# A change to a kernel

A Trainium2 kernel in raw Bass for eight cores. Each change is traced through the code before it is run; then its result is given, and at the end why.

## The inputs

From the reference program:

~~~python
kernel_name = 'mk_recurrent_d1_jaxref_1024_0d6967'
def setup_inputs(seed: int = 0):
    np.random.seed(seed)
    _w = jnp.asarray
    def _L0_attn_setup():
        import jax, jax.numpy as jnp
        import numpy as np
        import math
        D_MODEL = 1024
        N_HEADS = 16
        D_HEAD = D_MODEL // N_HEADS
        DECAY_MAX = 0.99
        LN_EPS = 1e-05
        def _decay_mask(S):
            i = jnp.arange(S, dtype=jnp.float32)[:, None]
            j = jnp.arange(S, dtype=jnp.float32)[None, :]
            diff = i - j
            return jnp.where(diff >= 0, jnp.power(jnp.float32(DECAY_MAX), diff), 0.0)
        key = jax.random.key(seed)
        ks = jax.random.split(key, 12)
        B, S = (2, 2048)
        x = jax.random.normal(ks[0], (B, S, D_MODEL), dtype=jnp.float32)
        def w(k):
            return jax.random.normal(k, (D_MODEL, D_MODEL), dtype=jnp.float32) * 0.02
        return {'x': x, 'Wq': w(ks[1]), 'bq': jnp.zeros((D_MODEL,), jnp.float32), 'Wk': w(ks[2]), 'bk': jnp.zeros((D_MODEL,), jnp.float32), 'Wv': w(ks[3]), 'bv': jnp.zeros((D_MODEL,), jnp.float32), 'Wg': w(ks[4]), 'bg': jnp.zeros((D_MODEL,), jnp.float32), 'Wo': w(ks[5]), 'bo': jnp.zeros((D_MODEL,), jnp.float32), 'gamma': jnp.ones((D_MODEL,), jnp.float32), 'beta': jnp.zeros((D_MODEL,), jnp.float32)}
    _L0_attn_in = _L0_attn_setup()
    def _L0_ffn_setup():
        import jax, jax.numpy as jnp
        import numpy as np
        N_EMBD = 1024
        N_STATE = 4096
        key = jax.random.key(seed)
        k_x, k_w1, k_b1, k_w2, k_b2 = jax.random.split(key, 5)
        x = jax.random.normal(k_x, (4, 2048, N_EMBD), dtype=jnp.float32)
        w1 = jax.random.normal(k_w1, (N_EMBD, N_STATE), dtype=jnp.float32) * (1.0 / np.sqrt(N_EMBD))
        b1 = jax.random.normal(k_b1, (N_STATE,), dtype=jnp.float32) * 0.02
        w2 = jax.random.normal(k_w2, (N_STATE, N_EMBD), dtype=jnp.float32) * (1.0 / np.sqrt(N_STATE))
        b2 = jax.random.normal(k_b2, (N_EMBD,), dtype=jnp.float32) * 0.02
        return {'x': x, 'w1': w1, 'b1': b1, 'w2': w2, 'b2': b2}
    _L0_ffn_in = _L0_ffn_setup()
    _d = {
        "L0_attn_x": _L0_attn_in["x"],
        "L0_attn_Wq": _L0_attn_in["Wq"],
        "L0_attn_bq": _L0_attn_in["bq"],
        "L0_attn_Wk": _L0_attn_in["Wk"],
        "L0_attn_bk": _L0_attn_in["bk"],
        "L0_attn_Wv": _L0_attn_in["Wv"],
        "L0_attn_bv": _L0_attn_in["bv"],
        "L0_attn_Wg": _L0_attn_in["Wg"],
        "L0_attn_bg": _L0_attn_in["bg"],
        "L0_attn_Wo": _L0_attn_in["Wo"],
        "L0_attn_bo": _L0_attn_in["bo"],
        "L0_attn_gamma": _L0_attn_in["gamma"],
        "L0_attn_beta": _L0_attn_in["beta"],
        "L0_ffn_w1": _L0_ffn_in["w1"],
        "L0_ffn_b1": _L0_ffn_in["b1"],
        "L0_ffn_w2": _L0_ffn_in["w2"],
        "L0_ffn_b2": _L0_ffn_in["b2"],
    }
    _x0 = _d["L0_attn_x"]
    _d["L0_attn_x"] = jax.random.normal(jax.random.fold_in(jax.random.key(seed), 1), (2, 8192, 1024), dtype=_x0.dtype)
    del _x0
    return _d
~~~

## The kernel

This version passes the check below. Parts that the changes do not touch are left out, as marked.

~~~python
import numpy as np
import ml_dtypes
from contextlib import ExitStack
import concourse.bass as bass
import concourse.mybir as mybir
from concourse.bass_utils import run_bass_kernel_spmd
F32 = mybir.dt.float32
BF16 = mybir.dt.bfloat16
I32 = mybir.dt.int32
AF = mybir.ActivationFunctionType
ALU = mybir.AluOpType
D = 0.99
SEG = 2048
PRE = 3072
CH = 128
NC = SEG // CH
NPT = PRE // 128
NPP = NPT // 2
TS = 10
NSL = 8
DM = 1024
NDM = DM // 128
NH, DH = 16, 64
NP = NH // 2
DFF = 4096
NDH = DFF // 128
EPS = 1e-5
MAGIC = 0x5f3759df
D128 = float(D ** 128)
NGF = 4
UN = [(q, 0, 512) for q in range(2 * NC - 1)] + [(2 * NC - 1, b0, w) for b0, w in
                                                 ((0, 256), (256, 128), (384, 128))]
UG = [0, 8, 16, 24, 34]
C_SQ, C_SUM, C_KD, C_EPS, C_BQ, C_BK, C_B1, C_MH, C_TRI, C_ID = 0, 26, 27, 28, 29, 37, 45, 77, 78, 206
C_IS = C_ID + 64
NCC = C_IS + NPT + 2
def build_nc():
    nc = bass.Bass("TRN2", target_bir_lowering=False, dynamic_dma_scratch_size=8192)
    xseg = nc.dram_tensor("xseg", [128, NC * DM], F32, kind="ExternalInput")
    cxp = nc.dram_tensor("cxp", [128, NCC + NPT * DM], F32, kind="ExternalInput")
    xpre = cxp[:, NCC:NCC + NPT * DM]
    Wq = nc.dram_tensor("Wq", [128, NDM * DM], F32, kind="ExternalInput")
    Wk = nc.dram_tensor("Wk", [128, NDM * DM], F32, kind="ExternalInput")
    Wv = nc.dram_tensor("Wv", [128, NDM * DM], F32, kind="ExternalInput")
    Wg = nc.dram_tensor("Wg", [128, NDM * DM], F32, kind="ExternalInput")
    Wo = nc.dram_tensor("Wo", [128, NDM * DM], F32, kind="ExternalInput")
    w1 = nc.dram_tensor("w1", [128, NDH * DM], F32, kind="ExternalInput")
    w2 = nc.dram_tensor("w2", [128, NDH * DM], F32, kind="ExternalInput")
    bkv = nc.dram_tensor("bkv", [128, 2 * DM], F32, kind="ExternalInput")
    bgb = nc.dram_tensor("bgb", [128, 3 * DM], F32, kind="ExternalInput")
    bob = nc.dram_tensor("bob", [128, DM], F32, kind="ExternalInput")
    b2b = nc.dram_tensor("b2b", [128, DM], F32, kind="ExternalInput")
    out = nc.dram_tensor("out", [SEG, DM], F32, kind="ExternalOutput")
    s_scr = nc.dram_tensor("s_scr", [SEG, DM], F32, kind="Internal")
    w1b = nc.dram_tensor("w1b", [128, 24 * DM], BF16, kind="Internal")
    w2b = nc.dram_tensor("w2b", [128, NDH * DM], BF16, kind="Internal")
    st = ExitStack()
    def SB(name, shape, dtype):
        return st.enter_context(nc.sbuf_tensor(name, shape, dtype))
    def PS(name, n):
        return st.enter_context(nc.psum_tensor(name, [128, n], F32))
    def SEM(name):
        return st.enter_context(nc.semaphore(name))
    WW = SB("WW", [128, 41056], BF16)
    W3 = WW[:, 0:24576]
    WGO = WW[:, 24576:40960]
    WXH = WW[:, 16384:16384 + 1028 * NPT].rearrange("p (j n) -> p j n", n=1028)
    W1A = SB("W1A", [128, 8192], BF16)
    xnT = SB("xnT", [128, 16384], BF16)
    AB = SB("AB", [128, 16384], BF16)
    CHB = SB("CHB", [128, 2 * NCC + 16384], BF16)
    cS = CHB[:, 0:2 * NCC].bitcast(F32)
    HB = CHB[:, 2 * NCC:2 * NCC + 16384]
    EB = SB("EB", [128, 5120], F32)
# ... lines 75 to 88 left out
    tri4 = cS[:, C_TRI:C_TRI + 128].unsqueeze(1).broadcast_to([128, 4, 128])
    def Wv_(dm, c0, n): return W3[:, 1024 * dm + c0:1024 * dm + c0 + n]
    def Wk_(dm, c0, n): return W3[:, 8192 + 1024 * dm + c0:8192 + 1024 * dm + c0 + n]
    def Wq_(dm, c0, n): return W3[:, 16384 + 1024 * dm + c0:16384 + 1024 * dm + c0 + n]
    def Wg_(dm, c0, n): return WGO[:, 1024 * dm + c0:1024 * dm + c0 + n]
    def Wo_(dm, c0, n): return WGO[:, 8192 + 1024 * dm + c0:8192 + 1024 * dm + c0 + n]
    def XH(j, c0, n):
        return WW[:, 16384 + 1028 * j + c0:16384 + 1028 * j + c0 + n]
    def MS(at, c0, n): return W1A[:, 1024 * at + c0:1024 * at + c0 + n]
    def w1_(k, dm):
        if k < 8:
            return W1A[:, 1024 * k + 128 * dm:1024 * k + 128 * dm + 128]
        return W3[:, 1024 * (k - 8) + 128 * dm:1024 * (k - 8) + 128 * dm + 128]
    def w2_(lt, c0, n):
        if lt < 16:
            return WGO[:, 1024 * lt + c0:1024 * lt + c0 + n]
        return AB[:, 1024 * (lt - 16) + c0:1024 * (lt - 16) + c0 + n]
    def xnT_(dm, t0, n):
        return xnT[:, 2048 * dm + t0:2048 * dm + t0 + n]
# ... lines 108 to 116 left out
    GG = AB[:, 14336:16384].bitcast(F32)
    xg = [HB[:, 4096:6144].bitcast(F32), HB[:, 6144:8192].bitcast(F32)]
    bkd = HB[:, 8192:9216]
    bvB = HB[:, 9216:10240]
    bgS = HB[:, 10240:12288].bitcast(F32)
    gmS = HB[:, 12288:14336].bitcast(F32)
    btS = HB[:, 14336:16384].bitcast(F32)
    tS = EB[:, 0:1024]
    sstg = [EB[:, 1024:2048], AB[:, 12288:14336].bitcast(F32)]
    As = EB[:, 2048:2560].bitcast(BF16)
    AsT = EB[:, 2560:3072].bitcast(BF16)
    AsT3 = AsT.rearrange("p (d n) -> p d n", n=128)
    S = EB[:, 3072:3584]
    S3 = S.rearrange("p (h n) -> p h n", n=64)
    Sbd = EB[:, 3584:4096].bitcast(BF16)
    Sbd3 = Sbd.rearrange("p (h n) -> p h n", n=128)
    boS = EB[:, 4096:5120]
    xpb = ([HB[:, 0:4096].bitcast(F32), HB[:, 4096:8192].bitcast(F32)]
           + [AB[:, 4096 * k:4096 * k + 4096].bitcast(F32) for k in range(4)]
           + [EB[:, 0:2048], EB[:, 2048:4096]]
           + [xnT[:, 4096 * k:4096 * k + 4096].bitcast(F32) for k in range(4)])
    TP = [AB[:, 10240 + 1024 * k:11264 + 1024 * k] for k in range(6)] + [
        EB[:, 0:512].bitcast(BF16), EB[:, 512:1024].bitcast(BF16)]
    zS = sstg[0]
    mB = As
    PX = AB[:, 0:1540].bitcast(F32)
    b2S = EB[:, 3072:4096]
    zF = [EB[:, 0:512], EB[:, 512:1024]]
    thF = [EB[:, 2048:2560], EB[:, 2560:3072]]
    sF = [EB[:, 4096:4608], EB[:, 4608:5120]]
    xF = [EB[:, 1024:1536], EB[:, 1536:2048]]
    ring = [PS("ring%d" % k, 512) for k in range(4)]
    psc = PS("psc", 1024)
    pR = PS("pR", 1024)
    ringb = [k[:, :].bitcast(BF16) for k in ring]
    bank = [ring[0][:, :], ring[1][:, :], ring[2][:, :], ring[3][:, :],
            psc[:, 0:512], psc[:, 512:1024], pR[:, 0:512], pR[:, 512:1024]]
    (U_K0, U_K1, U_TE, U_TO, U_G0, U_G1, U_V0, U_V1, U_Q0, U_Q1, U_KT, U_O0, U_O1) = range(13)
    def slot(i, u):
        return (13 * i + u) % 4
    def hslot(k):
        return (13 * NC + (k + 6 if k < 2 else k + 7 if k < 3 else k + 9 if k < 6
                           else k + 10 if k < 7 else k + 12)) % 4
    l_bkv, l_bg, l_bo = SEM("bkv_in"), SEM("bgb_in"), SEM("bo_in")
    l_b2 = SEM("b2_in")
    l_xt1 = [SEM("xpre_tile%d_in" % k) for k in range(NSL)]
    l_xp = [SEM("xpre_pair%d_in" % k) for k in range(NSL // 2, NPP)]
    l_xs = [SEM("xseg0_in"), SEM("xseg1_in")]
    l_wv, l_wk, l_wq, l_wg, l_wo = (SEM("wv_in"), SEM("wk_in"), SEM("wq_in"), SEM("wg_in"),
                                    SEM("wo_in"))
    l_w1a, l_w1c, l_w2c = SEM("w1a_in"), SEM("w1_cast"), SEM("w2_cast")
    l_w1r, l_w2g, l_w2o, l_w2h = SEM("w1r_in"), SEM("w2g_in"), SEM("w2o_in"), SEM("w2h_in")
    l_ss = [SEM("s0_stored"), SEM("s1_stored")]
    l_x = [SEM("x0_in"), SEM("x1_in")]
    l_s = [SEM("s0_in"), SEM("s1_in")]
    l_out = [SEM("out0_stored"), SEM("out1_stored")]
    p_x = SEM("m37_begun")
    p_m = SEM("m_summed")
    p_tr = SEM("m_transposed")
    p_z = SEM("z_summed")
    p_tp = SEM("tp_summed")
    p_s0 = SEM("s0_summed")
    p_k, p_v, p_q, p_g = SEM("k_summed"), SEM("v_summed"), SEM("q_summed"), SEM("g_summed")
    p_o = SEM("o_summed")
    p_sc, p_pv = SEM("scores_summed"), SEM("retained_summed")
    p_su = SEM("su_summed")
    p_kt, p_xt, p_at = SEM("k_transposed"), SEM("xn_transposed"), SEM("as_transposed")
    p_h, p_y = SEM("h_summed"), SEM("y_summed")
    d_ch = SEM("dve_chain")
    d_ve = SEM("variances")
    d_ln = SEM("xseg_stats")
    d_cb = SEM("cb_ready")
    d_pe = SEM("dve_prefix_evicted")
    d_zs, d_tp = SEM("z_ready"), SEM("tp_evicted")
    d_bk = SEM("bkd_ready")
    d_k, d_v, d_g = SEM("k_ready"), SEM("v_ready"), SEM("g_evicted")
    d_m = SEM("masked")
    d_su = SEM("state_ready")
    d_t, d_as = SEM("centred"), SEM("as_ready")
    d_z, d_u, d_w, d_o = SEM("z_evicted"), SEM("u_step"), SEM("w_step"), SEM("out_ready")
    a_xh = SEM("prefix_tiles")
    a_px = SEM("m37_kept")
    a_pe = SEM("act_prefix_evicted")
    a_xn, a_xt, a_at = SEM("xn_ready"), SEM("xnT_ready"), SEM("asT_ready")
    a_q, a_kt, a_sb, a_sig, a_o = (SEM("q_ready"), SEM("kt_ready"), SEM("sbd_ready"),
                                   SEM("sigmoid_ready"), SEM("o_evicted"))
    a_h, a_th = SEM("gelu_ready"), SEM("tanh_ready")
    g_nw = SEM("scale_step")
    g_xs = SEM("prefix_scales")
    g_ms, g_mb = SEM("zeroed"), SEM("mb_ready")
    g_gg, g_gb, g_s = SEM("gg_ready"), SEM("gb_ready"), SEM("s_ready")
    def sp_prog(e):
        e.dma_start(out=CHB[:, 0:2 * NCC + 2048].bitcast(F32), in_=cxp[:, 0:NCC + 1024]
                    ).then_inc(l_xt1[0], 16)
        for j in range(1, NSL):
            e.dma_start(out=xpb[j // 2][:, 1024 * (j % 2):1024 * (j % 2) + 1024],
                        in_=xpre[:, 1024 * j:1024 * j + 1024]).then_inc(l_xt1[j], 16)
        for pr in range(NSL // 2, NPP):
            e.dma_start(out=xpb[pr], in_=xpre[:, 2048 * pr:2048 * pr + 2048]
                        ).then_inc(l_xp[pr - NSL // 2], 16)
        def x_chunk(c):
            e.dma_start(out=xg[c % 2], in_=xseg[:, 1024 * c:1024 * c + 1024]
                        ).then_inc(l_xs[c % 2], 16)
        e.wait_ge(a_xh, 4)
        e.wait_ge(l_wv, 16)
        x_chunk(0)
        x_chunk(1)
        e.wait_ge(a_xn, 1)
        x_chunk(2)
        for i in range(NC + 2):
            if i + 3 < NC:
                e.wait_ge(a_xn, i + 2)
                x_chunk(i + 3)
            if i == NC - 1:
                e.wait_ge(p_q, 2 * NC)
                e.wait_ge(l_w1c, 16 * 6)
                e.dma_start(out=W3[:, :], in_=w1b[:, :]).then_inc(l_w1r, 16)
            if i == NC:
                e.wait_ge(p_g, 2 * NC)
                e.wait_ge(l_w2c, 16 * 8)
                e.dma_start(out=WGO[:, 0:8192], in_=w2b[:, 0:8192]).then_inc(l_w2g, 16)
            if i >= 2:
                o = i - 2
                e.wait_ge(g_s, o + 1)
                e.dma_start(out=s_scr[128 * o:128 * o + 128, :], in_=sstg[o % 2]).then_inc(l_ss[o % 2], 16)
        e.wait_ge(d_as, NC)
        e.wait_ge(p_pv, 4 * NC)
        e.wait_ge(l_ss[1], 8 * NC)
        e.dma_start(out=AB[:, :], in_=w2b[:, 16384:32768]).then_inc(l_w2h, 16)
        e.wait_ge(p_o, 2 * NC)
        e.dma_start(out=WGO[:, 8192:16384], in_=w2b[:, 8192:16384]).then_inc(l_w2o, 16)
        e.wait_ge(a_sb, 2 * NC)
        e.dma_start(out=b2S, in_=b2b[:, :]).then_inc(l_b2, 16)
        e.wait_ge(l_ss[0], 8 * NC)
        def again(q):
            n, c0 = q // 2, 512 * (q % 2)
            e.dma_start(out=xF[q % 2], in_=xseg[:, 1024 * n + c0:1024 * n + c0 + 512]
                        ).then_inc(l_x[q % 2], 16)
            e.dma_start(out=sF[q % 2], in_=s_scr[128 * n:128 * n + 128, c0:c0 + 512]
                        ).then_inc(l_s[q % 2], 16)
        again(0)
        again(1)
        for u, (q, b0, w) in enumerate(UN):
            n, c0 = q // 2, 512 * (q % 2) + b0
            e.wait_ge(d_o, u + 1)
            e.dma_start(out=out[128 * n:128 * n + 128, c0:c0 + w], in_=zF[q % 2][:, b0:b0 + w]
                        ).then_inc(l_out[q % 2], 16)
            if q + 2 < 2 * NC:
                again(q + 2)
        e.wait_ge(l_out[0], 16 * NC)
        e.wait_ge(l_out[1], 16 * (NC + 2))
    def pool_prog(e):
        e.wait_ge(l_xt1[0], 16)
        def scale(j):
            e.wait_ge(d_ve, j + 1)
            e.tensor_scalar(rs[:, j:j + 1], mvp[:, 2 * j + 1:2 * j + 2], EPS,
                            cS[:, C_IS + j:C_IS + j + 1], ALU.add, ALU.mult).then_inc(g_nw, 1)
            e.wait_ge(g_nw, 2 * j + 1)
            e.tensor_tensor(scA[:, j:j + 1], rs[:, j:j + 1], cS[:, C_MH:C_MH + 1],
                            ALU.pow).then_inc(g_nw, 1)
            e.wait_ge(g_nw, 2 * j + 2)
            e.tensor_scalar(biA[:, j:j + 1], mvp[:, 2 * j:2 * j + 1], -1.0, scA[:, j:j + 1],
                            ALU.mult, ALU.mult).then_inc(g_xs, 1)
        for j in range(NPT):
            scale(j)
            if j == NPT - 7:
                e.dma_start(out=W3[:, 0:8192], in_=Wv[:, :]).then_inc(l_wv, 16)
        e.dma_start(out=HB[:, 8192:10240], in_=bkv[:, :]).then_inc(l_bkv, 16)
        e.dma_start(out=W3[:, 8192:16384], in_=Wk[:, :]).then_inc(l_wk, 16)
        e.wait_ge(a_xh, 16)
        e.memset(Sbd, 0.0).then_inc(g_ms, 1)
        e.wait_ge(g_ms, 1)
        e.wait_ge(p_m, 8)
        e.wait_ge(d_pe, 6)
        e.wait_ge(a_pe, 4)
        e.tensor_copy(mB.rearrange("p (d n) -> p d n", n=128),
                      mcol[:, :].unsqueeze(2).broadcast_to([128, NDM, 128])).then_inc(g_mb, 1)
        e.dma_start(out=W3[:, 16384:24576], in_=Wq[:, :]).then_inc(l_wq, 16)
        e.dma_start(out=WGO[:, 0:8192], in_=Wg[:, :]).then_inc(l_wg, 16)
        e.dma_start(out=HB[:, 10240:16384].bitcast(F32), in_=bgb[:, :]).then_inc(l_bg, 16)
        e.dma_start(out=WGO[:, 8192:16384], in_=Wo[:, :]).then_inc(l_wo, 16)
        e.dma_start(out=boS, in_=bob[:, :]).then_inc(l_bo, 16)
        scale(NPT)
        scale(NPT + 1)
        e.wait_ge(p_tp, 8)
        e.dma_start(out=W1A[:, :], in_=w1[:, 0:8192]).then_inc(l_w1a, 16)
        e.wait_ge(l_bg, 16)
        e.wait_ge(g_ms, 1)
        for i in range(1, NC + 2):
            a, o = i - 1, i - 2
            if a < NC:
                e.wait_ge(a_sig, 2 * a + 2)
                if a >= 1:
                    e.wait_ge(d_t, a)
                    e.wait_ge(g_gb, a)
                if o >= 1:
                    e.wait_ge(g_s, o)
                e.tensor_tensor(GG, Gb, gmS, ALU.mult).then_inc(g_gg, 1)
                e.wait_ge(g_gg, a + 1)
                e.tensor_tensor(Gb, Gb, btS, ALU.mult).then_inc(g_gb, 1)
            if 1 <= i <= 6:
                k = i - 1
                e.dma_start(out=w1b[:, 4096 * k:4096 * k + 4096],
                            in_=w1[:, 8192 + 4096 * k:12288 + 4096 * k]).then_inc(l_w1c, 16)
            elif i <= 14:
                k = i - 7
                e.dma_start(out=w2b[:, 4096 * k:4096 * k + 4096],
# ... lines 324 to 326 left out
                e.wait_ge(g_gb, min(a + 1, NC))
                if o == 0:
                    e.wait_ge(l_bo, 16)
                e.tensor_tensor(sstg[o % 2], sstg[o % 2], boS, ALU.add).then_inc(g_s, 1)
    def dve_prog(v):
        nch = [0]
        def step(ins):
            nch[0] += 1
            ins.then_inc(d_ch, 1)
        def after_step():
            v.wait_ge(d_ch, nch[0])
        def bn(src, k):
            step(v.bn_stats(bnst[:, 12 * k:12 * k + 6], src[:, 0:512]))
            step(v.bn_stats(bnst[:, 12 * k + 6:12 * k + 12], src[:, 512:1024]))
            after_step()
            step(v.bn_aggr(mv[:, 2 * k:2 * k + 2], bnst[:, 12 * k:12 * k + 12]))
        def rsqrt(cs):
            after_step()
            step(v.tensor_scalar(nY.bitcast(I32)[:, cs], vE.bitcast(I32)[:, cs], 1, -1,
                                 ALU.logical_shift_right, ALU.bitwise_xor))
            after_step()
            step(v.tensor_scalar(nY.bitcast(I32)[:, cs], nY.bitcast(I32)[:, cs], MAGIC + 1,
                                 None, ALU.add))
            for _ in range(2):
                after_step()
                step(v.tensor_tensor(nT[:, cs], nY[:, cs], nY[:, cs], ALU.mult))
                after_step()
                step(v.scalar_tensor_tensor(nT[:, cs], nT[:, cs], -0.5, vE[:, cs],
                                            ALU.mult, ALU.mult))
                after_step()
                step(v.scalar_tensor_tensor(nY[:, cs], nT[:, cs], 1.5, nY[:, cs],
                                            ALU.add, ALU.mult))
            after_step()
        v.memset(zz[:, :], 0.0).then_inc(d_zz, 1)
        v.memset(warm[:, :], 1.0).then_inc(d_wm, 1)
        def stats(j):
            k = j % 4
            if j >= NPT:
                v.wait_ge(l_xs[j - NPT], 16)
                src = xg[j - NPT]
            else:
                if j < NSL:
                    v.wait_ge(l_xt1[j], 16)
                elif j % 2 == 0:
                    v.wait_ge(l_xp[(j - NSL) // 2], 16)
                src = xpb[j // 2][:, 1024 * (j % 2):1024 * (j % 2) + 1024]
            step(v.bn_stats(bnst[:, 12 * k:12 * k + 6], src[:, 0:512]))
            step(v.bn_stats(bnst[:, 12 * k + 6:12 * k + 12], src[:, 512:1024]))
            after_step()
            v.bn_aggr(mvp[:, 2 * j:2 * j + 2], bnst[:, 12 * k:12 * k + 12]).then_inc(d_ve, 1)
        for j in range(NPT):
            stats(j)
            if j == 0:
                v.wait_ge(l_xt1[0], 16)
                v.tensor_copy(WXH[:, :, 1024:1025], cS[:, C_SQ:C_SQ + NPT].unsqueeze(2)
                              ).then_inc(d_cb, 1)
        v.wait_ge(p_m, 1)
        v.tensor_copy(MS(0, 0, 512), bank[0]).then_inc(d_pe, 1)
        v.wait_ge(p_m, 2)
        v.tensor_copy(MS(1, 128, 448), bank[2][:, 0:448])
        v.tensor_copy(MS(4, 512, 64), bank[2][:, 448:512]).then_inc(d_pe, 1)
        v.wait_ge(p_m, 5)
        v.tensor_copy(MS(5, 640, 384), bank[6][:, 0:384])
        v.tensor_copy(mcol[:, 5:6], bank[6][:, 384:385])
        v.tensor_copy(MS(6, 768, 126), bank[6][:, 385:511]).then_inc(d_pe, 1)
        v.wait_ge(p_m, 6)
        v.tensor_copy(MS(2, 256, 380), bank[4][:, 0:380])
        v.tensor_copy(MS(6, 894, 130), bank[4][:, 380:510])
        v.tensor_copy(mcol[:, 6:7], bank[4][:, 510:511]).then_inc(d_pe, 1)
        v.wait_ge(p_m, 8)
        v.wait_ge(a_px, 2)
        v.tensor_tensor(MS(7, 896, 128), bank[1][:, 321:449], PX[:, 641:769], ALU.add)
        v.tensor_tensor(MS(3, 704, 320), bank[1][:, 0:320], PX[:, 320:640], ALU.add
                        ).then_inc(d_pe, 1)
        v.tensor_tensor(mcol[:, 3:4], bank[1][:, 320:321], PX[:, 640:641], ALU.add)
        v.tensor_tensor(mcol[:, 7:8], bank[1][:, 449:450], PX[:, 769:770], ALU.add)
        v.tensor_tensor(MS(3, 384, 320), bank[0][:, 0:320], PX[:, 0:320], ALU.add
# ... lines 404 to 439 left out
        psc3 = psc[:, :].rearrange("p (h n) -> p h n", n=128)
        def K(c):
            for ns in range(2):
                v.wait_ge(p_k, 2 * c + ns + 1)
                if c == 0:
                    v.wait_ge(d_bk, 1)
                if c >= 2:
                    v.wait_ge(p_su, 2 * (c - 1))
                v.scalar_tensor_tensor(Kt[c % 2][:, 512 * ns:512 * ns + 512],
                                       ring[slot(c, U_K0 + ns)][:, :], cS[:, C_KD:C_KD + 1],
                                       bkd[:, 512 * ns:512 * ns + 512], ALU.mult, ALU.add
                                       ).then_inc(d_k, 1)
        def V(c, ns):
            v.wait_ge(p_v, 2 * c + ns + 1)
            if c >= 2:
                v.wait_ge(p_su, 2 * (c - 1))
            v.tensor_tensor(Vb[c % 2][:, 512 * ns:512 * ns + 512], ring[slot(c, U_V0 + ns)][:, :],
                            bvB[:, 512 * ns:512 * ns + 512], ALU.add).then_inc(d_v, 1)
        def G(c, ns):
            if ns == 0 and c >= 1:
                v.wait_ge(d_as, c)
            v.wait_ge(p_g, 2 * c + ns + 1)
            if c == 0:
                v.wait_ge(l_bg, 16)
            v.tensor_tensor(Gb[:, 512 * ns:512 * ns + 512], ring[slot(c + 1, U_G0 + ns)][:, :],
                            bgS[:, 512 * ns:512 * ns + 512], ALU.add).then_inc(d_g, 1)
        def mask(a, b):
            v.wait_ge(p_sc, 4 * a + b + 1)
            if a >= 1:
                v.wait_ge(p_pv, 4 * (a - 1) + b + 1)
            v.tensor_tensor(Pb[b].rearrange("p (h n) -> p h n", n=128),
                            [psc, pR][b // 2][:, 512 * (b % 2):512 * (b % 2) + 512].rearrange(
                                "p (h n) -> p h n", n=128),
                            tri4, ALU.mult).then_inc(d_m, 1)
        def r_stats(a, ns):
            v.wait_ge(p_pv, 4 * a + 2 * ns + 2)
            step(v.bn_stats(bnst[:, 108 + 6 * ns:114 + 6 * ns], psc[:, 512 * ns:512 * ns + 512]))
        def x_stats(c):
            v.wait_ge(l_xs[c % 2], 16 * (c // 2 + 1))
            bn(xg[c % 2], 8)
            after_step()
            step(v.tensor_scalar(vE[:, 8:9], mv[:, 17:18], EPS, None, ALU.add))
        def x_scale(c):
            cs = slice(NPT + c, NPT + c + 1)
            step(v.tensor_copy(scA[:, cs], nY[:, 8:9]))
            v.scalar_tensor_tensor(biA[:, cs], mv[:, 16:17], -1.0, nY[:, 8:9],
                                   ALU.mult, ALU.mult).then_inc(d_ln, 1)
        def r_scale(k):
            after_step()
            step(v.bn_aggr(mv[:, 18:20], bnst[:, 108:120]))
            after_step()
            step(v.tensor_tensor(vE[:, 9:10], mv[:, 19:20], cS[:, C_EPS:C_EPS + 1], ALU.add))
            rsqrt(slice(k, 10))
        def state(a):
            for hh in range(2):
                r0 = 64 * hh
                v.wait_ge(p_su, 2 * a + 2)
                v.wait_ge(a_sb, 2 * a + 2)
                v.scalar_tensor_tensor(S3[r0:r0 + 64], S3[r0:r0 + 64], D128,
                                       pR3[r0:r0 + 64, :, r0:r0 + 64], ALU.mult, ALU.add
                                       ).then_inc(d_su, 1)
        def late(a):
            v.wait_ge(g_gg, a + 1)
            v.scalar_tensor_tensor(tS, psc[:, :], mv[:, 18:19], GG, ALU.subtract, ALU.mult
                                   ).then_inc(d_t, 1)
            v.wait_ge(d_t, a + 1)
            v.wait_ge(g_gb, a + 1)
            if a >= 1:
                v.wait_ge(p_at, a)
            v.scalar_tensor_tensor(As, tS, nY[:, 9:10], Gb, ALU.mult, ALU.add
                                   ).then_inc(d_as, 1)
        K(0)
        v.wait_ge(p_s0, 1)
        after_step()
        for hh in range(2):
            r0 = 64 * hh
            v.tensor_tensor(S3[r0:r0 + 64], S3[r0:r0 + 64], psc3[r0:r0 + 64, :, r0:r0 + 64],
                            ALU.add).then_inc(d_su, 1)
        V(0, 0)
        V(0, 1)
        x_stats(2)
        rsqrt(slice(8, 9))
        x_scale(2)
        for i in range(1, NC + 1):
            a = i - 1
            if i < NC:
                K(i)
            for b in range(4):
                mask(a, b)
            G(a, 0)
            G(a, 1)
            if i < NC:
                V(i, 0)
            r_stats(a, 0)
            r_stats(a, 1)
            if i < NC:
                V(i, 1)
                state(a)
            if i + 2 < NC:
                x_stats(i + 2)
                r_scale(8)
                x_scale(i + 2)
            else:
                r_scale(9)
            late(a)
        v.wait_ge(l_b2, 16)
        for u, (q, b0, w) in enumerate(UN):
            z, th, sq, xq = [k[q % 2][:, b0:b0 + w] for k in (zF, thF, sF, xF)]
            c0 = 512 * (q % 2) + b0
            v.wait_ge(p_y, u + 1)
            if q >= 2:
                v.wait_ge(l_out[q % 2], 16 * (q // 2))
            v.tensor_tensor(z, bank[4 + u % 4][:, 0:w], b2S[:, c0:c0 + w], ALU.add).then_inc(d_z, 1)
            v.wait_ge(d_z, u + 1)
            v.wait_ge(l_s[q % 2], 16 * (q // 2 + 1))
            v.scalar_tensor_tensor(sq, z, 0.5, sq, ALU.mult, ALU.mult).then_inc(d_w, 1)
            v.wait_ge(d_w, u + 1)
            v.wait_ge(a_th, u + 1)
            v.scalar_tensor_tensor(th, th, 1.0, sq, ALU.add, ALU.mult).then_inc(d_u, 1)
            v.wait_ge(d_u, u + 1)
            v.wait_ge(l_x[q % 2], 16 * (q // 2 + 1))
            v.tensor_tensor(z, th, xq, ALU.add).then_inc(d_o, 1)
    def act_prog(a):
        def xnorm(c):
            if c < 2:
                a.wait_ge(g_xs, NPT + 2)
            else:
                a.wait_ge(d_ln, c - 1)
            if c >= 1:
                a.wait_ge(p_xt, c)
            a.activation(xnb, xg[c % 2], AF.Identity, bias=biA[:, NPT + c:NPT + c + 1],
                         scale=scA[:, NPT + c:NPT + c + 1]).then_inc(a_xn, 1)
        def xT(c):
            a.wait_ge(p_xt, c + 1)
            a.copy(xnT3[:, :, 128 * c:128 * c + 128],
                   ringb[slot(0, U_TO) if c else 0].rearrange("p (d n) -> p d n", n=128)
                   ).then_inc(a_xt, 1)
        def Q(c, half):
            a.wait_ge(p_q, 2 * c + half + 1)
            if c >= 2:
                a.wait_ge(p_pv, 4 * (c - 1))
            for f in range(4 * half, 4 * half + 4):
                k = a.activation(Qb[c % 2][:, 128 * f:128 * f + 128],
                                 ring[slot(c, [U_Q0, U_Q1][half])]
                                 [:, 128 * (f % 4):128 * (f % 4) + 128],
                                 AF.Identity, bias=cS[:, C_BQ + f:C_BQ + f + 1])
            k.then_inc(a_q, 1)
        def KT(c):
            a.wait_ge(p_kt, c + 1)
            if c >= 1:
                a.wait_ge(p_sc, 4 * c)
            a.copy(KTb, ringb[slot(c, U_KT if c else U_TE)]).then_inc(a_kt, 1)
        def sbd(c):
            a.wait_ge(d_su, 2 * c + 2)
            if c == 0:
                a.wait_ge(g_ms, 1)
            else:
                a.wait_ge(p_pv, 4 * c)
            for hh in range(2):
                r0 = 64 * hh
                a.activation(Sbd3[r0:r0 + 64, :, r0:r0 + 64], S3[r0:r0 + 64], AF.Copy,
                             scale=D128).then_inc(a_sb, 1)
        def sig(c):
            for ns in range(2):
                a.wait_ge(d_g, 2 * c + ns + 1)
                g = Gb[:, 512 * ns:512 * ns + 512]
                a.activation(g, g, AF.Sigmoid).then_inc(a_sig, 1)
        def turned(i):
            halves = [ringb[slot(i, U_TE)], ringb[slot(i, U_TO)]]
            if i + 1 < NC:
                a.wait_ge(p_xt, i + 2)
            if i >= 2:
                a.wait_ge(p_at, i - 1)
                if i >= 3:
                    a.wait_ge(p_o, 2 * (i - 2))
                for h in range(2):
                    k = a.copy(AsT3[:, :, 64 * h:64 * h + 64],
                               halves[h][:, 0:512].rearrange("p (d n) -> p d n", n=64))
                k.then_inc(a_at, 1)
            if i + 1 < NC:
                for h in range(2):
                    t0 = 128 * (i + 1) + 64 * h
                    k = a.copy(xnT3[:, :, t0:t0 + 64],
                               halves[h][:, 512:1024].rearrange("p (d n) -> p d n", n=64))
                k.then_inc(a_xt, 1)
        def asT(o, k):
            a.wait_ge(p_at, o + 1)
            if o >= 1:
                a.wait_ge(p_o, 2 * o)
            a.copy(AsT, ringb[k]).then_inc(a_at, 1)
        def O(o, ns, k):
            a.wait_ge(p_o, 2 * o + ns + 1)
            if o >= 2 and ns == 0:
                a.wait_ge(l_ss[o % 2], 16 * (o // 2))
            a.copy(sstg[o % 2][:, 512 * ns:512 * ns + 512], ring[k][:, :]).then_inc(a_o, 1)
        def gelu(g, lt):
            k = 32 * g + lt
            a.wait_ge(p_h, k + 1)
            if lt == 0 and g >= 1:
                a.wait_ge(p_y, 8 * g)
            if k == 8:
                a.wait_ge(d_g, 2 * NC)
                a.wait_ge(g_gb, NC)
            a.activation(HB[:, 512 * lt:512 * lt + 512], ring[hslot(k)][:, :], AF.Gelu,
                         bias=cS[:, C_B1 + lt:C_B1 + lt + 1]).then_inc(a_h, 1)
        a.wait_ge(d_wm, 1)
        a.activation(warm[:, :], warm[:, :], AF.Sigmoid)
        for j in range(NPT):
            a.wait_ge(g_xs, j + 1)
            a.activation(XH(j, 0, 1024),
                         xpb[j // 2][:, 1024 * (j % 2):1024 * (j % 2) + 1024],
                         AF.Identity, bias=biA[:, j:j + 1], scale=scA[:, j:j + 1]
                         ).then_inc(a_xh, 1)
            if j == TS + 1:
                a.wait_ge(p_x, 1)
                a.copy(PX[:, 0:320], bank[0][:, 0:320]).then_inc(a_px, 1)
                a.copy(PX[:, 320:770], bank[1][:, 0:450]).then_inc(a_px, 1)
        a.wait_ge(p_m, 1)
        a.copy(MS(0, 512, 512), bank[1]).then_inc(a_pe, 1)
        a.wait_ge(p_m, 3)
        a.copy(mcol[:, 1:2], bank[3][:, 448:449])
        a.copy(mcol[:, 0:1], bank[3][:, 449:450])
        a.copy(MS(1, 576, 448), bank[3][:, 0:448]).then_inc(a_pe, 1)
        a.wait_ge(p_m, 4)
        a.copy(mcol[:, 4:5], bank[7][:, 448:449])
        a.copy(MS(4, 576, 448), bank[7][:, 0:448]).then_inc(a_pe, 1)
        a.wait_ge(p_m, 7)
        a.copy(mcol[:, 2:3], bank[5][:, 388:389])
        a.copy(MS(2, 636, 388), bank[5][:, 0:388]).then_inc(a_pe, 1)
        a.wait_ge(p_tr, 2)
        a.copy(MS3[:, 2:8, 128:256],
               bank[7].bitcast(BF16)[:, 0:768].rearrange("p (b n) -> p b n", n=128)
               ).then_inc(a_pe, 1)
        a.wait_ge(p_tr, 6)
        a.copy(MS(7, 768, 128), bank[3].bitcast(BF16)[:, 640:768])
        a.copy(MS3[:, 5:8, 512:640],
               bank[3].bitcast(BF16)[:, 0:384].rearrange("p (b n) -> p b n", n=128)
               ).then_inc(a_pe, 1)
        a.copy(MS3[:, 6:8, 640:768],
               bank[3].bitcast(BF16)[:, 384:640].rearrange("p (b n) -> p b n", n=128)
               ).then_inc(a_pe, 1)
        xnorm(0)
        xT(0)
        xnorm(1)
        KT(0)
        xT(1)
        Q(0, 0)
        Q(0, 1)
        sbd(0)
        xnorm(2)
        for i in range(1, NC):
            o = i - 2
            turned(i)
            sig(i - 1)
            Q(i, 0)
            Q(i, 1)
            KT(i)
            if o >= 0:
                O(o, 0, slot(i, U_O0))
                O(o, 1, slot(i, U_O1))
            sbd(i)
            if i + 2 < NC:
                xnorm(i + 2)
        sig(NC - 1)
        gelu(0, 0)
        gelu(0, 1)
        asT(NC - 2, slot(NC, 8))
        gelu(0, 2)
        O(NC - 2, 0, slot(NC, 10))
        O(NC - 2, 1, slot(NC, 11))
        gelu(0, 3)
        gelu(0, 4)
        gelu(0, 5)
        asT(NC - 1, slot(NC, 15))
        gelu(0, 6)
        O(NC - 1, 0, slot(NC, 17))
        O(NC - 1, 1, slot(NC, 18))
        gelu(0, 7)
        for lt in range(8, NDH):
            gelu(0, lt)
        for g in range(NGF):
            if g >= 1:
                for lt in range(NDH):
                    gelu(g, lt)
            for u in range(UG[g], UG[g + 1]):
                q, b0, w = UN[u]
                a.wait_ge(d_z, u + 1)
                if u >= 2:
# ... lines 728 to 730 left out
    def pe_prog(t):
        def mm(o, l, r, start, stop):
            return t.matmul(o, l, r, start=start, stop=stop, skip_group_check=True)
# ... lines 734 to 736 left out
        def row0(j, s0, s1):
            mm(bank[0], XH(j, 0, 128), XH(j, 0, 512), s0, s1)
            return mm(bank[1], XH(j, 0, 128), XH(j, 512, 512), s0, s1)
        def rows37(j, s0, s1):
            mm(bank[0][:, 0:320], XH(j, 384, 128), XH(j, 384, 320), s0, s1)
            mm(bank[1][:, 0:321], XH(j, 384, 128), XH(j, 704, 321), s0, s1)
            return mm(bank[1][:, 321:450], XH(j, 896, 128), XH(j, 896, 129), False, s1)
        t.wait_ge(d_cb, 1)
        for j in range(NPT):
            t.wait_ge(a_xh, j + 1)
            s0, s1 = j == 0, j == NPT - 1
            if j < TS:
                i = rows37(j, s0, j == TS - 1)
                if j == TS - 1:
                    i.then_inc(p_x, 1)
            elif j > TS + 1:
                k1 = row0(j, False, s1)
            mm(bank[2][:, 0:448], XH(j, 128, 128), XH(j, 128, 448), s0, s1)
# ... lines 755 to 762 left out
            k7 = mm(bank[5][:, 0:389], XH(j, 256, 128), XH(j, 636, 389), s0, s1)
            if j == TS + 1:
                t.wait_ge(a_px, 2)
                for jj in range(TS + 2):
                    row0(jj, jj == 0, False)
            if s1:
                for k in (k1, k2, k3, k4, k5, k6, k7):
                    k.then_inc(p_m, 1)
        def turn(at, bk, k0):
            for k, bt in enumerate(range(at + 1, NDM)):
                i = t.transpose(bank[bk].bitcast(BF16)[:, 128 * (k0 + k):128 * (k0 + k) + 128],
                                MS(at, 128 * bt, 128), ident)
            i.then_inc(p_tr, 1)
        t.wait_ge(d_pe, 1)
        t.wait_ge(a_pe, 1)
        for j in range(TS, NPT):
            i = rows37(j, j == TS, j == NPT - 1)
        i.then_inc(p_m, 1)
        t.wait_ge(d_pe, 4)
# ... lines 782 to 788 left out
        def z():
            t.wait_ge(g_mb, 1)
            for ns in range(2):
                for at in range(NDM):
                    i = mm(bank[ns], mB[:, 128 * at:128 * at + 128], Wv_(at, 512 * ns, 512),
                           at == 0, at == NDM - 1)
                i.then_inc(p_z, 1)
        def xT(c):
            t.wait_ge(a_xn, c + 1)
            if c == 0:
                t.wait_ge(d_zs, 2)
            k = ringb[slot(0, U_TO) if c else 0]
            for dm in range(NDM):
                i = t.transpose(k[:, 128 * dm:128 * dm + 128], xnb[:, 128 * dm:128 * dm + 128],
                                ident)
            i.then_inc(p_xt, 1)
        for n in range(NDM):
            at = 7 - n
            if n == 0:
                t.wait_ge(l_wv, 16)
            if n == 1:
                t.wait_ge(d_pe, 8)
                turn(3, 2, 0)
                t.wait_ge(a_pe, 7)
            if n >= 2:
                t.wait_ge(d_tp, n - 1)
            if n == 4:
                t.wait_ge(d_pe, 9)
            for bt in ((0, 1, 2, 4, 5, 6, 3, 7) if n == 0 else range(NDM)):
                if n == 0 and bt == 3:
                    t.wait_ge(d_pe, 5)
                for ns in range(2):
                    i = mm([psc, pR][n % 2][:, 512 * ns:512 * ns + 512],
                           MS(bt, 128 * at, 128), Wv_(bt, 512 * ns, 512),
                           bt == 0, bt == NDM - 1)
            i.then_inc(p_tp, 1)
            if n == 1:
                z()
            if n == 5:
                xT(0)
        def K(c):
            t.wait_ge(a_xt, c + 1)
            for ns in range(2):
                if c == 0:
                    t.wait_ge(l_wk, 16)
                elif ns == 0:
                    t.wait_ge(a_q, 2 * c)
                elif c == 1:
                    t.wait_ge(d_v, 1)
                else:
                    t.wait_ge(a_kt, c)
                for dm in range(NDM):
                    i = mm(ring[slot(c, U_K0 + ns)][:, :], xnT_(dm, 128 * c, 128),
                           Wk_(dm, 512 * ns, 512), dm == 0, dm == NDM - 1)
                i.then_inc(p_k, 1)
        def V(c, ns):
            if c == 0:
                t.wait_ge([a_kt, a_xt][ns], 1 + ns)
            else:
                if c + 1 < NC:
                    t.wait_ge(a_xt, c + 2)
                if c >= 2:
                    t.wait_ge(a_at, c - 1)
            for dm in range(NDM):
                i = mm(ring[slot(c, U_V0 + ns)][:, :], xnT_(dm, 128 * c, 128),
                       Wv_(dm, 512 * ns, 512), dm == 0, dm == NDM - 1)
            i.then_inc(p_v, 1)
        def Q(c, half):
            if c == 0:
                t.wait_ge(l_wq, 16)
                t.wait_ge(d_k, half + 1)
            else:
                t.wait_ge(d_g, 2 * c - 1 + half)
            for f in range(4 * half, 4 * half + 4):
                for dm in range(NDM):
                    i = mm(ring[slot(c, [U_Q0, U_Q1][half])]
                           [:, 128 * (f % 4):128 * (f % 4) + 128],
                           Wq_(dm, 128 * f, 128), xnT_(dm, 128 * c, 128), dm == 0, dm == NDM - 1)
            i.then_inc(p_q, 1)
        def G(c, ns):
            if c + 1 < NC:
                t.wait_ge(d_k, 2 * c + 3 + ns)
            for dm in range(NDM):
                i = mm(ring[slot(c + 1, U_G0 + ns)][:, :], xnT_(dm, 128 * c, 128),
                       Wg_(dm, 512 * ns, 512), dm == 0, dm == NDM - 1)
            i.then_inc(p_g, 1)
        def KT(c):
            t.wait_ge(d_k, 2 * c + 2)
            if c >= 1:
                t.wait_ge(d_v, 2 * c + 1)
            k = ringb[slot(c, U_KT if c else U_TE)]
            for hp in range(NP):
                i = t.transpose(k[:, 128 * hp:128 * hp + 128],
                                Kt[c % 2][:, 128 * hp:128 * hp + 128], ident)
            i.then_inc(p_kt, 1)
# ... lines 884 to 897 left out
        def retained(a):
            t.wait_ge(a_sb, 2 * a + 2)
            t.wait_ge(d_v, 2 * a + 2)
            for b in range(4):
                t.wait_ge(d_m, 4 * a + b + 1)
                if b % 2 == 0:
                    for hp in range(2 * b, 2 * b + 4):
                        mm(psc[:, 128 * hp:128 * hp + 128], Qb[a % 2][:, 128 * hp:128 * hp + 128],
                           Sbd[:, 128 * hp:128 * hp + 128], hp % 4 == 0, False)
                for k in range(4):
                    h = 8 * (b // 2) + 2 * k + b % 2
                    i = mm(psc[:, 64 * h:64 * h + 64], Pb[b][:, 128 * k:128 * k + 128],
                           Vb[a % 2][:, 64 * h:64 * h + 64], False, True)
                i.then_inc(p_pv, 1)
        def su(a):
            t.wait_ge(d_m, 4 * a + 4)
            for hp in range(NP):
                i = mm(pR[:, 128 * hp:128 * hp + 128], Kt[a % 2][:, 128 * hp:128 * hp + 128],
                       Vb[a % 2][:, 128 * hp:128 * hp + 128], True, True)
                if hp % 4 == 3:
                    i.then_inc(p_su, 1)
        def asT(o, k):
            t.wait_ge(d_as, o + 1)
            for dm in range(NDM):
                i = t.transpose(ringb[k][:, 128 * dm:128 * dm + 128],
                                As[:, 128 * dm:128 * dm + 128], ident)
            i.then_inc(p_at, 1)
# ... lines 925 to 937 left out
                    t.transpose(te[:, c1:c1 + 64], src[0:64, 128 * dm:128 * dm + 128],
                                ident[0:64, 0:64])
                    k = t.transpose(to[:, c1:c1 + 64], src[64:128, 128 * dm:128 * dm + 128],
                                    ident[64:128, 64:128])
                k.then_inc(done, 1)
        def O(o, ns, k):
            t.wait_ge(a_at, o + 1)
            if o == 0:
                t.wait_ge(l_wo, 16)
            for dm in range(NDM):
                i = mm(ring[k][:, :], AsT[:, 128 * dm:128 * dm + 128], Wo_(dm, 512 * ns, 512),
                       dm == 0, dm == NDM - 1)
            i.then_inc(p_o, 1)
        t.wait_ge(d_zs, 2)
        K(0)
        t.wait_ge(d_tp, 8)
        for hp in range(NP):
            for at in range(NDM):
                i = mm(psc[:, 128 * hp:128 * hp + 128], Wk_(at, 128 * hp, 128),
                       TP[at][:, 128 * hp:128 * hp + 128], at == 0, at == NDM - 1)
        i.then_inc(p_s0, 1)
        KT(0)
        xT(1)
        Q(0, 0)
        Q(0, 1)
        V(0, 0)
        V(0, 1)
        t.wait_ge(l_wg, 16)
        for i in range(1, NC):
            a, o = i - 1, i - 2
            K(i)
            scores(a)
            turns(i)
            G(a, 0)
            G(a, 1)
            V(i, 0)
            retained(a)
            su(a)
            V(i, 1)
            Q(i, 0)
            Q(i, 1)
            KT(i)
            if o >= 0:
                t.wait_ge(d_v, 2 * i + 2)
                O(o, 0, slot(i, U_O0))
                t.wait_ge(a_q, 2 * i + 1)
                O(o, 1, slot(i, U_O1))
        def H(g, lt):
            for dm in range(NDM):
                i = mm(ring[hslot(32 * g + lt)][:, :], w1_(lt, dm), xnT_(dm, 512 * g, 512),
                       dm == 0, dm == NDM - 1)
            i.then_inc(p_h, 1)
        a = NC - 1
        scores(a)
        t.wait_ge(a_q, 2 * NC)
        G(a, 0)
        t.wait_ge(a_kt, NC)
        G(a, 1)
        retained(a)
        t.wait_ge(l_w1a, 16)
        t.wait_ge(a_o, 2 * NC - 5)
        H(0, 0)
        t.wait_ge(a_o, 2 * NC - 4)
        H(0, 1)
        t.wait_ge(d_g, 2 * NC)
        asT(NC - 2, slot(NC, 8))
        H(0, 2)
        t.wait_ge(a_h, 1)
        O(NC - 2, 0, slot(NC, 10))
        t.wait_ge(a_h, 2)
        O(NC - 2, 1, slot(NC, 11))
        t.wait_ge(a_at, NC - 1)
        H(0, 3)
        t.wait_ge(a_h, 3)
        H(0, 4)
        t.wait_ge(a_o, 2 * NC - 3)
        H(0, 5)
        t.wait_ge(a_o, 2 * NC - 2)
        asT(NC - 1, slot(NC, 15))
        t.wait_ge(a_h, 4)
# ... lines 1018 to 1036 left out
        for g in range(NGF):
# ... lines 1038 to 1046 left out
            for u in range(UG[g], UG[g + 1]):
# ... lines 1048 to 1051 left out
                for lt in range(NDH):
                    if u == UG[g]:
                        t.wait_ge(a_h, 32 * g + lt + 1)
                    i = mm(bank[4 + u % 4][:, 0:w],
                           HB[:, 512 * lt + 128 * it:512 * lt + 128 * it + 128],
                           w2_(lt, c0, w), lt == 0, lt == NDH - 1)
                i.then_inc(p_y, 1)
# ... lines 1059 to 1066 left out
def _pm(a, nt, n):
    return np.ascontiguousarray(
        np.asarray(a, np.float32).reshape(nt, 128, n)
        .transpose(1, 0, 2).reshape(128, nt * n))
def _host_consts():
    j = np.arange(128, dtype=np.float64)
    kd = D ** (128 - j)
    tri = (np.arange(128)[None, :] >= np.arange(128)[:, None]).astype(np.float32)
    ident = np.eye(128, dtype=ml_dtypes.bfloat16).view(np.float32)
    return kd[:, None], EPS * 64.0 * kd[:, None] ** 2, tri, ident
def shared_inputs(inputs):
    f32 = np.float32
    def rows(*vs):
        v = np.concatenate([np.asarray(v, f32).reshape(-1) for v in vs])
        return np.ascontiguousarray(np.broadcast_to(v[None, :], (128, v.size)))
    w1 = np.asarray(inputs["L0_ffn_w1"], f32).reshape(NDM, 128, NDH, 128)
    return dict(
        Wq=_pm(inputs["L0_attn_Wq"], NDM, DM),
        Wk=_pm(inputs["L0_attn_Wk"], NDM, DM),
        Wv=_pm(inputs["L0_attn_Wv"], NDM, DM),
        Wg=_pm(inputs["L0_attn_Wg"], NDM, DM),
# ... lines 1088 to 1094 left out
def core_inputs(inputs, core, shared=None):
# ... lines 1096 to 1098 left out
    t0 = SEG * seg
    xseg = np.ascontiguousarray(x[b, t0:t0 + SEG], f32)
    xpre = np.zeros((PRE, DM), f32)
    lo = max(0, t0 - PRE)
# ... lines 1103 to 1108 left out
    def colT(v, nt):
        return np.asarray(v, f32).reshape(nt, 128).T
# ... lines 1111 to 1118 left out
    m = dict(shared if shared is not None else shared_inputs(inputs))
    m.update(xseg=_pm(xseg, NC, DM),
             cxp=np.ascontiguousarray(np.concatenate([cst, _pm(xpre, NPT, DM)], axis=1), dtype=f32))
    return m
def kernel(**inputs):
    shared = shared_inputs(inputs)
    in_maps = [core_inputs(inputs, core, shared) for core in range(8)]
    nc = build_nc()
    res = run_bass_kernel_spmd(nc, in_maps, core_ids=list(range(8)))
    shards = [res.results[i]["out"] for i in range(8)]
    full = np.concatenate(shards, axis=0).reshape(2, 8192, 1024)
    return np.ascontiguousarray(full.astype(np.float32))
if __name__ == "__main__":
# ... lines 1132 to 1134 left out
    }
    for nm in ["Wq", "Wk", "Wv", "Wg", "Wo"]:
        ins["L0_attn_" + nm] = (rng.standard_normal((1024, 1024)) * 0.02).astype(np.float32)
    for nm in ["bq", "bk", "bv", "bg", "bo", "gamma", "beta"]:
# ... lines 1139 to 1147 left out
~~~

## The check

Each version is built for the chip and then run in the instruction-level simulator with its race detector on. The run must end, and the outputs must be finite and agree with the reference within bounds. A version can fail by a data race, a semaphore race, a deadlock, NaN or inf, wrong values, a read of memory that it has not written, or a refusal by the build. The simulator fills memory that was never written with NaN and refuses most reads of bytes that still belong to an earlier tile.

## Change 1, to the kernel above

~~~diff
--- before.py
+++ after.py
@@ -16,7 +16,7 @@
 NC = SEG // CH
 NPT = PRE // 128
 NPP = NPT // 2
-TS = 10
+TS = 6
 NSL = 8
 DM = 1024
 NDM = DM // 128
@@ -162,6 +162,7 @@
     l_xt1 = [SEM("xpre_tile%d_in" % k) for k in range(NSL)]
     l_xp = [SEM("xpre_pair%d_in" % k) for k in range(NSL // 2, NPP)]
     l_xs = [SEM("xseg0_in"), SEM("xseg1_in")]
+    l_x01 = SEM("xseg_first_in")
     l_wv, l_wk, l_wq, l_wg, l_wo = (SEM("wv_in"), SEM("wk_in"), SEM("wq_in"), SEM("wg_in"),
                                     SEM("wo_in"))
     l_w1a, l_w1c, l_w2c = SEM("w1a_in"), SEM("w1_cast"), SEM("w2_cast")
@@ -219,8 +220,7 @@
                         ).then_inc(l_xs[c % 2], 16)
         e.wait_ge(a_xh, 4)
         e.wait_ge(l_wv, 16)
-        x_chunk(0)
-        x_chunk(1)
+        e.dma_start(out=HB[:, 4096:8192].bitcast(F32), in_=xseg[:, 0:2048]).then_inc(l_x01, 16)
         e.wait_ge(a_xn, 1)
         x_chunk(2)
         for i in range(NC + 2):
@@ -282,7 +282,9 @@
             if j == NPT - 7:
                 e.dma_start(out=W3[:, 0:8192], in_=Wv[:, :]).then_inc(l_wv, 16)
         e.dma_start(out=HB[:, 8192:10240], in_=bkv[:, :]).then_inc(l_bkv, 16)
-        e.dma_start(out=W3[:, 8192:16384], in_=Wk[:, :]).then_inc(l_wk, 16)
+        for h in range(2):
+            e.dma_start(out=W3[:, 8192 + 4096 * h:12288 + 4096 * h],
+                        in_=Wk[:, 4096 * h:4096 * h + 4096]).then_inc(l_wk, 16)
         e.wait_ge(a_xh, 16)
         e.memset(Sbd, 0.0).then_inc(g_ms, 1)
         e.wait_ge(g_ms, 1)
@@ -362,7 +364,7 @@
         def stats(j):
             k = j % 4
             if j >= NPT:
-                v.wait_ge(l_xs[j - NPT], 16)
+                v.wait_ge(l_x01, 16)
                 src = xg[j - NPT]
             else:
                 if j < NSL:
@@ -475,7 +477,7 @@
             v.wait_ge(p_pv, 4 * a + 2 * ns + 2)
             step(v.bn_stats(bnst[:, 108 + 6 * ns:114 + 6 * ns], psc[:, 512 * ns:512 * ns + 512]))
         def x_stats(c):
-            v.wait_ge(l_xs[c % 2], 16 * (c // 2 + 1))
+            v.wait_ge(l_xs[c % 2], 16 * (c // 2))
             bn(xg[c % 2], 8)
             after_step()
             step(v.tensor_scalar(vE[:, 8:9], mv[:, 17:18], EPS, None, ALU.add))
@@ -509,6 +511,9 @@
             v.scalar_tensor_tensor(As, tS, nY[:, 9:10], Gb, ALU.mult, ALU.add
                                    ).then_inc(d_as, 1)
         K(0)
+        x_stats(2)
+        rsqrt(slice(8, 9))
+        x_scale(2)
         v.wait_ge(p_s0, 1)
         after_step()
         for hh in range(2):
@@ -517,9 +522,6 @@
                             ALU.add).then_inc(d_su, 1)
         V(0, 0)
         V(0, 1)
-        x_stats(2)
-        rsqrt(slice(8, 9))
-        x_scale(2)
         for i in range(1, NC + 1):
             a = i - 1
             if i < NC:
@@ -528,19 +530,23 @@
                 mask(a, b)
             G(a, 0)
             G(a, 1)
+            if i + 2 < NC:
+                x_stats(i + 2)
             if i < NC:
                 V(i, 0)
             r_stats(a, 0)
             r_stats(a, 1)
-            if i < NC:
+            if 1 < i < NC:
                 V(i, 1)
-                state(a)
             if i + 2 < NC:
-                x_stats(i + 2)
                 r_scale(8)
                 x_scale(i + 2)
             else:
                 r_scale(9)
+            if i == 1:
+                V(i, 1)
+            if i < NC:
+                state(a)
             late(a)
         v.wait_ge(l_b2, 16)
         for u, (q, b0, w) in enumerate(UN):
@@ -685,8 +691,8 @@
         xT(1)
         Q(0, 0)
         Q(0, 1)
+        xnorm(2)
         sbd(0)
-        xnorm(2)
         for i in range(1, NC):
             o = i - 2
             turned(i)
@@ -973,9 +979,12 @@
             V(i, 0)
             retained(a)
             su(a)
-            V(i, 1)
+            if i > 1:
+                V(i, 1)
             Q(i, 0)
             Q(i, 1)
+            if i == 1:
+                V(i, 1)
             KT(i)
             if o >= 0:
                 t.wait_ge(d_v, 2 * i + 2)
~~~

### Trace

**Step 1, the hunks in order.**
- `TS` goes from 10 to 6: the split point of the row-3/7 sums in banks 0 and 1, and of the `PX` copy in AB.
- New semaphore `l_x01`.
- SP: two `x_chunk` loads become one DMA into `HB[:, 4096:8192]`, counted on `l_x01`.
- Pool: the Wk load becomes two DMAs, each adding 16 to `l_wk`, into W3 8192:12288 and 12288:16384.
- DVE `stats(j >= NPT)` waits `l_x01`; `x_stats(c)` waits `16 * (c // 2)`.
- DVE: `x_stats(2)`, `rsqrt` and `x_scale(2)` move ahead of `p_s0`.
- DVE loop: `x_stats(i + 2)` moves before `V(i, 0)`, `V(1, 1)` after the scale work, `state(a)` after `r_scale`.
- ACT: `xnorm(2)` before `sbd(0)`.
- PE: for i = 1, `V(1, 1)` goes after both Q halves.

**Step 2, TS.** PE runs `rows37` for j = 0..5, and j = 5 raises `p_x`. ACT at j = 7 raises `a_xh` to 8, then waits `p_x` and copies banks 0 and 1 to `PX`. PE at j = 7 needs `a_xh` 8, which precedes that wait, then waits `a_px` 2 and runs `row0` for jj = 0..7. Trips j = 8..23 run `row0(j)`, so `k1` exists at j = 23. Later `rows37` covers 6..23 with start at j = 6. Thus rows 3 and 7 get 0..5 from `PX` and 6..23 from the bank, and row 0 gets all 24 tiles once.

Does `PX`, AB 0:1540, overwrite a live tile? It lies in `xpb[2]`, tile 4. ACT normalised tile 4 three trips earlier, and its `p_x` wait covers that read, since PE raises `p_x` after `a_xh` 6; its `g_xs` wait covers DVE's statistics. No second load targets `xpb[2]`. The first `row0` has start set on both banks and follows `a_px` 2. This closes.

**Step 3, the first two x chunks.** `HB[:, 4096:8192].bitcast(F32)` holds 2048 floats: `xg[0]` then `xg[1]`, matching `xseg[:, 0:2048]`. The bytes were tiles 2 and 3, and `a_xh` 4 ends their reads. Both late statistics wait `l_x01` 16, the full count of the one DMA. `xnorm(0)` and `xnorm(1)` follow through `g_xs` NPT + 2. Chunk 2 now brings `l_xs[0]` to 16 and chunk 3 brings `l_xs[1]` to 16; `c // 2` is 1 for both. Chunk 4 gives 32 and waits 32; chunk 15 gives 112 and waits 112. Chunk 4 is issued only after `a_xn` 3, hence after chunk 2's wait was met, so slot reuse does not mix counts. The renumbering agrees.

**Step 4, the Wk load.** The loop issues two DMAs with `.then_inc(l_wk, 16)`, so the total is 32. Nothing stands between their issues. The first fills dm 0..3 of Wk, the second dm 4..7.

The reader is PE's `K(0)`: `if c == 0: t.wait_ge(l_wk, 16)`, followed by `for dm in range(NDM)` over `Wk_(dm, 512 * ns, 512)`. The diff leaves that wait at 16. Both trips, ns = 0 and ns = 1, read all eight dm blocks, thus both halves.

Does 16 mean the first half at least? The Trainium skill's DMA page says each DMA's sixteen engines post +1 separately, and that two DMAs in flight sharing one semaphore can meet the earlier threshold by a mixture of their increments. It also says that nothing orders DMAs across engines. So 16 can be met by the first DMA, the second, or parts of each. In no case does it cover both: 32 is needed.

**Step 5, can another path cover the second half?** After issuing, Pool waits `a_xh`, `g_ms`, `p_m`, `d_pe` and `a_pe`; none comes from these DMAs. `K(0)` is also preceded by `t.wait_ge(d_zs, 2)` and `a_xt` 1, which derive from the prefix sums and x. Later Pool DMAs carry their own semaphores, and no printed wait on the way to `K(0)` asks for one of them. Lines 404 to 439 and 782 to 788 are not shown. However, they are unchanged, and the passing kernel raises `l_wk` only to 16, so a wait there for 32 would have hung it. No hidden wait can ask for the full count. The fault stands: an ambiguous threshold at the wait, and behind it unordered reads of W3 12288:16384.

**Step 6, the DVE and ACT moves.** Can `x_stats(2)` before `p_s0` deadlock? It needs chunk 2, after `a_xn` 1, from `xnorm(0)`, which depends on the prefix scales only. ACT's `xnorm(2)` then needs `d_ln` 1 and `p_xt` 2, which PE reaches without `sbd(0)`. No cycle.

In the loop, DVE trip i needs chunk i + 2, which SP issues after `a_xn` i + 1. For i = 4 that is `xnorm(4)`, at the end of ACT trip 2, plus SP's earlier `g_s` 1 from `O(0)`; both depend on DVE trips already done. Statistics use bnst 96:108 for x and 108:120 for the retained rows, mv 16:18 and 18:20, so the interleaving keeps them apart, and `r_scale` begins with `after_step()`.

**Step 7, the V(1, 1) move.** For c = 1 the ring slots are V0 3, V1 0, Q0 1, Q1 2, KT 3. `Q(1, half)` waits `d_g` 1 and 2 for slots 1 and 2; `V(1, 1)` waits `a_xt` 3 for slot 0; `KT(1)` waits `d_v` 3 for slot 3. DVE raises `d_g` 2 before it waits for `V(1, 1)`, so the new order advances. Moved `state(0)` still waits `p_su` 2 and `a_sb` 2, and ACT's `sbd(1)` still waits `d_su` 4. The guards inside `scores` and `turns` are left out and are not judged.

**Step 8, weighing.** The only fault found is `l_wk`. It is structural on every schedule, even if both halves have landed in time in one run, since the detector judges ordering. Two names fit: a wait that either DMA's increments can meet, and the read of the unwaited half. The wait comes before the first matmul of `K(0)`, so the semaphore race is expected first, with a data race on W3 the near alternative.

Verdict before the run: it fails with a semaphore race (chance of passing: 4 in 100).

### Result

The version failed with a semaphore race.

~~~text
SemaphoreRace: PE (I-653) waits for semaphore $126 wk_in >= 16, which can be met by Pool (I-9974) (incremented it to 16) and also by Pool (I-9975) (incremented it to 32): on hardware the wait may pass after either.
~~~

## Trying a fix

Steps 4 and 5 already found this fault. The message's semaphore $126 is `wk_in`, PE I-653 is the `l_wk` wait in `K(0)`, and Pool I-9974 and I-9975 are the two Wk halves. The repair has to make that one printed wait ask for both increments, 32.

~~~diff
--- before.py
+++ after.py
@@ -837,5 +837,5 @@
             for ns in range(2):
                 if c == 0:
-                    t.wait_ge(l_wk, 16)
+                    t.wait_ge(l_wk, 32)
                 elif ns == 0:
                     t.wait_ge(a_q, 2 * c)
~~~

At 32 both Wk DMAs have completed, so no mixture of increments can meet the wait early and all eight blocks `K(0)` reads are ordered. The sum 2 × 16 reaches 32, and Pool issues both DMAs without needing `K(0)`, so no deadlock arises. The remaining risk is a second fault from the moved `V(1, 1)` or `state(a)`, whose partners `scores` and `turns` are left out; the printed guards held in the trace. Chance of passing: 88 in 100.

The patched version passed the check.

The pass confirms that the wait for 32 cures the fault: both Wk loads are now ordered before `K(0)`; the patched version was not run on a chip. Both trips need all eight dm blocks, so 32 is not more order than needed, and the split into two DMAs is kept. The moves of `V(1, 1)` and `state(a)` passed with it; neither was run alone.

## Why change 1 failed

A wait is sound only at a count that no mixture of increments can reach before the data it guards has landed; where two DMAs in flight share one semaphore, that is their full total. The Trainium skill's DMA page gives the rule for a chip, so PE there could multiply by Wk bytes not yet loaded. Before the change a single DMA supplied the whole count.

The trace in hindsight. Step 4 decided it: two increments of 16 against an unchanged wait for 16, with all eight dm blocks read afterwards.

Step 6 is false where it says that `xnorm(0)` "depends on the prefix scales only". It waits `g_xs` NPT + 2 = 26, which includes scales 24 and 25, taken from x chunks 0 and 1. It also stands behind ACT's waits on `p_m` and `p_tr`.

Step 5 argued about left-out lines from the passing kernel's total of 16; no line shows them directly. Step 7 left the guards in `scores` and `turns` unjudged. The later pass settles for the checker the moves of steps 2, 3, 6 and 7. The data race that step 8 named as the near alternative cannot arise in the patched version, because its wait asks for 32.

To carry over. When one DMA is split into several on the same semaphore, add up the new total. While the pieces may be in flight together, every wait that guards the buffer, or any one piece of it, must ask for that total; one DMA's count can be met by a mixture before any given piece has landed. A smaller count serves for a piece only where the later DMA is ordered after the wait or after the increments that the wait counts, or where the piece has its own semaphore.
